# Softmax correction factors moved from ScalarE to GpSimd, and the evacuation of the attention accumulator rebalanced between VectorE and ScalarE

A Trainium2 kernel in raw Bass, reviewed for correctness before it was run.

## The reference

~~~python
import numpy as np
import jax
import jax.numpy as jnp
def _softmax(x, axis=-1):
    return jax.nn.softmax(x, axis=axis)
def _gelu(x):
    return jax.nn.gelu(x, approximate=True)
def _silu(x):
    return jax.nn.silu(x)
def _sigmoid(x):
    return jax.nn.sigmoid(x)
def _layernorm(x, axis=-1, eps=1e-05):
    m = jnp.mean(x, axis=axis, keepdims=True)
    v = jnp.var(x, axis=axis, keepdims=True)
    return (x - m) / jnp.sqrt(v + eps)
def _scatter_add(tgt, idx, src, axis=0):
    return tgt.at[idx].add(src)
def _segment_sum(src, seg, n):
    return jax.ops.segment_sum(src, seg, n)
kernel_name = 'mk_adaln_d1_jaxref_r4_218331'
def setup_inputs(seed: int=0):
    np.random.seed(seed)
    _w = jnp.asarray
    def _L0_attn_setup():
        import jax, jax.numpy as jnp
        import numpy as np
        KEY_DIM = 16
        key = jax.random.key(seed)
        k1, k2, k3, k4, k5 = jax.random.split(key, 5)
        B, N, D, H, KD, VD = (2, 512, 256, 16, 16, 64)
        return {'x': jax.random.normal(k1, (B, N, D), dtype=jnp.float32), 'query_proj': jax.random.normal(k2, (H, KD, D), dtype=jnp.float32) * 0.02, 'key_proj': jax.random.normal(k3, (H, KD, D), dtype=jnp.float32) * 0.02, 'value_proj': jax.random.normal(k4, (H, VD, D), dtype=jnp.float32) * 0.02, 'output_proj': jax.random.normal(k5, (D, H, VD), dtype=jnp.float32) * 0.02}
    _L0_attn_in = _L0_attn_setup()
    def _L0_ffn_setup():
        import jax, jax.numpy as jnp
        import numpy as np
        BLOCK = 16
        _GRID = jnp.array([0.0, 0.5, 1.0, 1.5, 2.0, 3.0, 4.0, 6.0], dtype=jnp.float32)
        _MID = jnp.array([0.25, 0.75, 1.25, 1.75, 2.5, 3.5, 5.0], dtype=jnp.float32)
        def fp4_quant_dequant(x):
            shape = x.shape
            xb = x.reshape(shape[:-1] + (shape[-1] // BLOCK, BLOCK))
            scale = jnp.max(jnp.abs(xb), axis=-1, keepdims=True) / 6.0
            scale = jnp.maximum(scale, jnp.float32(1e-12))
            xn = xb / scale
            idx = jnp.searchsorted(_MID, jnp.abs(xn))
            q = _GRID[idx] * jnp.sign(xn) * scale
            return q.reshape(shape)
        def fp4_linear(x, w):
            xq = fp4_quant_dequant(x)
            wq = fp4_quant_dequant(w)
            return jnp.einsum('bsk,nk->bsn', xq, wq)
        key = jax.random.key(seed)
        k1, k2, k3, k4 = jax.random.split(key, 4)
        H, I = (256, 704)
        x = jax.random.normal(k1, (4, 1024, H), dtype=jnp.float32)
        w_gate = jax.random.normal(k2, (I, H), dtype=jnp.float32) * 0.02
        w_up = jax.random.normal(k3, (I, H), dtype=jnp.float32) * 0.02
        w_down = jax.random.normal(k4, (H, I), dtype=jnp.float32) * 0.02
        return {'x': x, 'w_gate': w_gate, 'w_up': w_up, 'w_down': w_down}
    _L0_ffn_in = _L0_ffn_setup()
    _L0_c = _w((lambda *s: np.random.randn(*s).astype(np.float32) * 0.05)(2, 256))
    _L0_wmod = _w((lambda *s: np.random.randn(*s).astype(np.float32) * 0.05)(256, 6 * 256) * 256 ** (-0.5))
    _d = {'L0_attn_x': _L0_attn_in['x'], 'L0_attn_query_proj': _L0_attn_in['query_proj'], 'L0_attn_key_proj': _L0_attn_in['key_proj'], 'L0_attn_value_proj': _L0_attn_in['value_proj'], 'L0_attn_output_proj': _L0_attn_in['output_proj'], 'L0_ffn_w_gate': _L0_ffn_in['w_gate'], 'L0_ffn_w_up': _L0_ffn_in['w_up'], 'L0_ffn_w_down': _L0_ffn_in['w_down'], 'L0_c': _L0_c, 'L0_wmod': _L0_wmod}
    _x0 = _d['L0_attn_x']
    _d['L0_attn_x'] = jax.random.normal(jax.random.fold_in(jax.random.key(seed), 1), (2, 2048, 256), dtype=_x0.dtype)
    del _x0
    return _d
def reference(L0_attn_x, L0_attn_query_proj, L0_attn_key_proj, L0_attn_value_proj, L0_attn_output_proj, L0_ffn_w_gate, L0_ffn_w_up, L0_ffn_w_down, L0_c, L0_wmod):
    def _L0_attn_ref(x, query_proj, key_proj, value_proj, output_proj):
        import jax, jax.numpy as jnp
        import numpy as np
        KEY_DIM = 16
        q = jnp.einsum('bnd,hkd->bnhk', x, query_proj)
        k = jnp.einsum('bnd,hkd->bnhk', x, key_proj)
        v = jnp.einsum('bnd,hvd->bnhv', x, value_proj)
        sim = jnp.einsum('bnkh,bmhk->bnhm', q, k)
        scale = jnp.asarray(1.0 / np.sqrt(KEY_DIM), dtype=sim.dtype)
        attn = jax.nn.softmax(sim * scale, axis=1)
        o = jnp.einsum('bnhm,bmhv->bnhv', attn, v)
        return jnp.einsum('bnhv,dhv->bnd', o, output_proj)
    def _L0_ffn_ref(x, w_gate, w_up, w_down):
        import jax, jax.numpy as jnp
        import numpy as np
        BLOCK = 16
        _GRID = jnp.array([0.0, 0.5, 1.0, 1.5, 2.0, 3.0, 4.0, 6.0], dtype=jnp.float32)
        _MID = jnp.array([0.25, 0.75, 1.25, 1.75, 2.5, 3.5, 5.0], dtype=jnp.float32)
        def fp4_quant_dequant(x):
            shape = x.shape
            xb = x.reshape(shape[:-1] + (shape[-1] // BLOCK, BLOCK))
            scale = jnp.max(jnp.abs(xb), axis=-1, keepdims=True) / 6.0
            scale = jnp.maximum(scale, jnp.float32(1e-12))
            xn = xb / scale
            idx = jnp.searchsorted(_MID, jnp.abs(xn))
            q = _GRID[idx] * jnp.sign(xn) * scale
            return q.reshape(shape)
        def fp4_linear(x, w):
            xq = fp4_quant_dequant(x)
            wq = fp4_quant_dequant(w)
            return jnp.einsum('bsk,nk->bsn', xq, wq)
        gate = fp4_linear(x, w_gate)
        y = fp4_linear(x, w_up)
        h = jax.nn.silu(gate) * y
        return fp4_linear(h, w_down)
    x = L0_attn_x
    mod = (_silu(L0_c) @ L0_wmod).reshape(L0_c.shape[0], 6, 1, -1)
    sa, ca, ga, sb, cb, gb = (mod[:, 0], mod[:, 1], mod[:, 2], mod[:, 3], mod[:, 4], mod[:, 5])
    ga = (2 * (ga >= 0) - 1) * jnp.maximum(jnp.abs(ga), 0.25)
    gb = (2 * (gb >= 0) - 1) * jnp.maximum(jnp.abs(gb), 0.25)
    h = _layernorm(x, axis=-1) * (1 + ca) + sa
    x = x + ga * _L0_attn_ref(h, L0_attn_query_proj, L0_attn_key_proj, L0_attn_value_proj, L0_attn_output_proj)
    h = _layernorm(x, axis=-1) * (1 + cb) + sb
    x = x + gb * _L0_ffn_ref(h, L0_ffn_w_gate, L0_ffn_w_up, L0_ffn_w_down)
    return x
_drawn_inputs = setup_inputs
def setup_inputs(seed=0):
    import zlib
    import numpy as np
    out = dict(_drawn_inputs(seed))
    spreads = {}
    factors = {'L0_attn_query_proj': 8.0,
     'L0_attn_key_proj': 8.0,
     'L0_attn_value_proj': 8.0,
     'L0_attn_output_proj': 8.0,
     'L0_ffn_w_gate': 7.731,
     'L0_ffn_w_up': 7.375,
     'L0_ffn_w_down': 7.314,
     'L0_c': 7.198,
     'L0_wmod': 7.369}
    for name, (base, spread) in spreads.items():
        noise = np.random.default_rng([zlib.crc32(name.encode()), seed]).standard_normal(out[name].shape)
        drawn = base * np.exp(spread * noise) if base else spread * noise
        out[name] = jnp.asarray(drawn.astype(out[name].dtype))
    for name, factor in factors.items():
        out[name] = (out[name] * factor).astype(out[name].dtype)
    return out
~~~

## The kernel before

This version passed the check below.

Parts that the change does not touch are left out, as marked.

~~~python
import concourse.bass as bass
from concourse import mybir
from contextlib import ExitStack
F32 = mybir.dt.float32
F16 = mybir.dt.float16
BF16 = mybir.dt.bfloat16
I32 = mybir.dt.int32
F32R = mybir.dt.float32r
ALU = mybir.AluOpType
ACT = mybir.ActivationFunctionType
AX = mybir.AxisListType
B, N, D, H, VD, F = 2, 2048, 256, 16, 64, 704
HV = H * VD
P = 128
NT = N // P
EPS = 1e-5
BELOW_ONE = 1.0 - 2.0 ** -24
SNAP = 1.5 * 2.0 ** 22
EXPONENT = 0x7F800000
SQUARE = (2.0 ** 23 / 12.0) ** 0.5
FLOOR = 5461.0 * 1024.0
LEAST = 1e-30
GROUP = 4
NG = NT // GROUP
JT = H * NT
JG = JT // GROUP
UNITS = 2 * JT
LAG = 7
ERING = 8
EARLY = 9
FCH = 6
TILES = B * NT
QUADS = TILES // GROUP
V_AT, E_AT = 98272, 163808
WV_AT, WO_AT, OST_AT, VP_AT, WGU_AT, WQ_AT, WK_AT = 90080, 81888, 73696, 67552, 56288, 54240, 52192
HI_AT, ST_AT = 48096, 35808
class Tally:
    def __init__(self, sem, step=1):
        self.sem, self.step = sem, step
    def past(self, k):
        return self.sem, self.step * (k + 1)
# ... lines 42 to 47 left out
def bank_uses():
    tables, lasts = [], []
    for b in range(B):
        early = [("qk", (b * NG + g) * 4 + r) for g in range(NG) for r in range(4)]
        early += [("v", 2 * b * NT + n) for n in range(8)]
        early += [("rows", n) for n in range(2)] if b == 0 else []
        early += [("v", 2 * b * NT + n) for n in range(8, 2 * EARLY)]
        early += [("gu", n) for n in range(6)] if b == 0 else [("dn", n) for n in range(4)]
        order = [(use, t % 4) for t, use in enumerate(early)]
        order += [(("v", 2 * b * NT + n), 2 + n % 2) for n in range(2 * EARLY, 2 * NT)]
        table, last = {}, [None] * 4
        for use, q in order:
            table[use] = (q, last[q])
# ... lines 61 to 64 left out
def adaln_block(nc, x, cT, wmod, wq, wk, wv, wo, wgu, wd, out):
    ctx = ExitStack()
    with ctx:
        def sb(name, shape, dt=F32):
            return ctx.enter_context(nc.sbuf_tensor(name, shape, dt))
        def place(name, shape, at, dt=F32):
            return nc.alloc_sbuf_tensor_at(name, shape, dt, offset=at)
        def tally(name, step=1):
            return Tally(ctx.enter_context(nc.semaphore(name)), step)
        def own(name):
            return Own(ctx.enter_context(nc.semaphore(name)))
        pe, act, dve, pool, sp = nc.tensor, nc.scalar, nc.vector, nc.gpsimd, nc.sync
        qk_d = nc.dram_tensor("qk_parts", [B, 2, 2, 256, N], F16).ap()
        o_d = nc.dram_tensor("o_heads", [B, 2, HV, N], F32).ap()
        rows_d = nc.dram_tensor("mod_rows", [4, B, D], F32).ap()
# ... lines 80 to 94 left out
        cb1 = sb("cb1", [P, B, D])
        a1 = sb("a1", [P, 2, B])
        sa = sb("sa", [P, 2, B])
        most = sb("most", [P, 2, 2, B])
        bound = sb("bound", [P, 2, 2, B])
        even = sb("even", [P, 2, 2, B])
        ident = sb("ident", [P, P])
        ost = place("ost", [P, 1024], OST_AT)
        ost_hi = place("ost_hi", [P, 1024], OST_AT + 4096, F32R)
        vp = place("vp", [P, 3, GROUP, 2, VD], VP_AT)
        nm = sb("nm", [P, 4, GROUP, 2])
        ssum = sb("ssum", [P, 4, GROUP, 2])
        dlt = sb("dlt", [P, 4, GROUP, 2])
        cor = sb("cor", [P, 4, GROUP, 2])
        wsum = sb("wsum", [P, 4, GROUP, 2])
        tot = sb("tot", [P, 4, GROUP])
        rtot = sb("rtot", [P, 4, GROUP])
        mone = sb("mone", [P, GROUP])
        fac = sb("fac", [P, 4, GROUP, 2])
        st6 = sb("st6", [P, NG, GROUP, 6])
        mv = sb("mv", [P, NG, GROUP, 2])
        ve = sb("ve", [P, NG, GROUP])
        rstd = sb("rstd", [P, NG, GROUP])
        mhalf = sb("mhalf", [P, GROUP])
        quarter4 = sb("quarter4", [P, 2, B])
        sc4 = sb("sc4", [P, 4, 2, B])
        qs = sb("qs", [P, 3, 88])
        constants = sb("constants", [P, 2])
        epsilon, zero = constants[:, 0:1], constants[:, 1:2]
        shifts = sb("shifts", [P, 4])
        nmean, shift = shifts[:, 0:2], shifts[:, 2:4]
        slot = [ctx.enter_context(nc.psum_tensor(f"slot{i}", [P, 1024], F32)) for i in range(3)]
        acc = ctx.enter_context(nc.psum_tensor("acc", [P, 1024], F32))
        quarter = [slot[2][:, 0:512], slot[2][:, 512:1024], acc[:, 0:512], acc[:, 512:1024]]
        def region(tensor, at, *shape):
            size = 1
            for s in shape:
# ... lines 132 to 189 left out
        gu = [slot[0], slot[1]]
        tp = slot[2]
        proj = [slot[i][:, 0:D] for i in range(3)] + [acc[:, 0:D]] * (TILES - 3)
        def down_at(i):
            return acc[:, 512:512 + D] if i + 1 < TILES else acc[:, 0:D]
        def mix_range(i):
            return 0 if 0 <= i - 3 < TILES else F, F + D if 0 <= i - 1 < TILES else F
        got_c, got_mod, got_mod2 = tally("got_c", 16), tally("got_mod", 16), tally("got_mod2", 16)
        got_qkw, got_wv, got_wo = tally("got_qkw", 32), tally("got_wv", 16), tally("got_wo", 16)
        got_gu, got_wd, rows_out, got_rows = tally("got_gu", 16), tally("got_wd", 32), tally("rows_out", 16), tally("got_rows", 64)
        got_x = [tally(f"got_x{g}", 16) for g in range(NG)]
        part_out = [[tally(f"part_out{p}_{r}", 16) for r in range(4)] for p in range(2)]
        stack_in = [tally(f"stack_in{s}", 128) for s in range(2)]
        o_out = tally("o_out", 64)
        o_in = [tally(f"o_in{s}", 32) for s in range(2)]
        x_in = [tally(f"x_in{s}", 16) for s in range(2)]
        out_out = [tally(f"out_out{s}", 16) for s in range(3)]
        made_ident, made_half, rstd_made, wv_low = tally("made_ident"), tally("made_half"), tally("rstd_made"), tally("wv_low")
        diff_made, vp_made = tally("diff_made"), tally("vp_made")
        wsq_made, root_made = tally("wsq_made"), tally("root_made")
        wo_split, wd_folded, spread = tally("wo_split"), tally("wd_folded"), tally("spread")
        head_split = tally("head_split")
        input_made, in_scaled, hid_scaled = tally("input_made"), tally("in_scaled"), tally("hid_scaled")
        pool_own = own("pool_own")
        c_exp, wqk_high, wv_high, tok_out = tally("c_exp"), tally("wqk_high"), tally("wv_high"), tally("tok_out")
        part_high, v_act, gu_turned = tally("part_high"), tally("v_act"), tally("gu_turned")
        dn_turned, exped, cor_made, took_high = tally("dn_turned"), tally("exped"), tally("cor_made"), tally("took_high")
        wgu_high, wdb_high, xq_high, hq_high = tally("wgu_high"), tally("wdb_high"), tally("xq_high"), tally("hq_high")
        silu_made, mix_squared, zx_made = tally("silu_made"), tally("mix_squared"), tally("zx_made")
        c_silu, mod_cols, xn_made, var_made = tally("c_silu"), tally("mod_cols"), tally("xn_made"), tally("var_made")
        part_low, wqk_low, tok_low, v_dve = tally("part_low"), tally("wqk_low"), tally("tok_low"), tally("v_dve")
        most_made, ratio_made, even_made = tally("most_made"), tally("ratio_made"), tally("even_made")
        rows_read, rows_made, gu_quant, dn_quant = tally("rows_read"), tally("rows_made"), tally("gu_quant"), tally("dn_quant")
        maxed, took_low = tally("maxed"), tally("took_low")
        wgu_low, wdb_low, x2_made, moments = tally("wgu_low"), tally("wdb_low"), tally("x2_made"), tally("moments")
        var2_made, hid_mul, out_made = tally("var2_made"), tally("hid_mul"), tally("out_made")
        mix_normal, mix_added, mix_snapped = tally("mix_normal"), tally("mix_added"), tally("mix_snapped")
        xq_low, hq_low = tally("xq_low"), tally("hq_low")
        dve_own = own("dve_own")
        mod_mm, rows_mm, tok_turned, qk_mm = tally("mod_mm"), tally("rows_mm"), tally("tok_turned"), tally("qk_mm")
        v_mm, gu_turn, dn_turn, scored = tally("v_mm"), tally("gu_turn"), tally("dn_turn"), tally("scored")
        half_attended = tally("half_attended")
        attended, bound_mm, proj_mm, x_turned = tally("attended"), tally("bound_mm"), tally("proj_mm"), tally("x_turned")
        gate_mm, up_mm, h_turned, down_mm = tally("gate_mm"), tally("up_mm"), tally("h_turned"), tally("down_mm")
        rstd2_made = tally("rstd2_made")
        uses, last_uses = bank_uses()
        def quarter_read(use):
# ... lines 237 to 239 left out
            if kind == "v":
                return v_dve.past(n // 2) if n % 2 else v_act.past(n // 2)
            if kind == "rows":
                return rows_read.past(n)
            if kind == "gu":
                return gu_turned.past(n)
            return dn_turned.past((0, 2, 3, 5)[n])
        def quarter_of(b, kind, n):
            return quarter[uses[b][kind, n][0]]
# ... lines 249 to 256 left out
        def load_stack(b, h):
            s = h % 2
            if h >= 2:
                sp.wait_ge(*scored.past(b * UNITS + 2 * ((h - 2) * NT + NT - 1) + 1))
            rows = slice(h * 16, h * 16 + 16)
            q, k = qk_d[b, 0, :, rows, :], qk_d[b, 1, :, rows, :]
# ... lines 263 to 269 left out
        def store_head(b, h):
            sp.wait_ge(*head_split.past(4 * (b * H + h) + 3))
            for part, src in enumerate((ost_hi[:, :].bitcast(F32), ost[:, :])):
                for half in range(2):
                    sp.dma_start(o_d[b, part, h * VD:(h + 1) * VD, half * 1024:(half + 1) * 1024],
                                 src[half * VD:(half + 1) * VD, :]).then_inc(o_out.sem, 16)
        def load_heads(u):
            b, r = divmod(u, NT // 2)
# ... lines 278 to 288 left out
        def sync_program():
# ... lines 290 to 297 left out
            for b in range(B):
# ... lines 299 to 318 left out
                for j in range(JT + LAG):
# ... lines 320 to 326 left out
                    if j == JT - 8 and b + 1 < B:
                        sp.wait_ge(*vp_made.past(b * JG + JG - 4))
                        for g in range(NG):
                            load_x(b + 1, g)
                    if j in (JT - 8, JT - 4) and b == B - 1:
                        q = (j - JT + 8) // 4
                        sp.wait_ge(*vp_made.past(b * JG + JG - 4 + q))
                        load_heads(q)
                    if j == JT and b == B - 1:
                        sp.wait_ge(*vp_made.past(b * JG + JG - 2))
                        for q in range(2):
                            load_tokens(q)
# ... lines 339 to 365 left out
        def turn_tokens(b, g):
# ... lines 367 to 370 left out
            elif b:
                pe.wait_ge(*exped.past(b * UNITS - 1))
            elif g == 1:
                pe.wait_ge(*ratio_made.past(0))
# ... lines 375 to 381 left out
        def take_quarter(b, kind, n):
# ... lines 383 to 387 left out
            elif b and q < 2:
                pe.wait_ge(*exped.past(b * UNITS - 1))
            elif b:
                pe.wait_ge(*(took_low if q == 2 else took_high).past(b * H - 1))
            return quarter[q]
        def bounds():
# ... lines 394 to 440 left out
        def prepare_pe(b):
# ... lines 442 to 464 left out
            else:
                turn_gate_up()
        def scores(b, j, half):
            h, i = divmod(j, NT)
            u = 2 * j + half
# ... lines 470 to 472 left out
            if u >= 3:
                pe.wait_ge(*exped.past(b * UNITS + u - 3))
            elif s < 2:
                pe.wait_ge(*tok_out.past(b * NG + 2 + s))
# ... lines 477 to 485 left out
        def attend(b, n):
# ... lines 487 to 491 left out
            if step == 0 and gi == 0:
                pe.wait_ge(*vp_made.past(b * JG + g))
            if step == 0 and i == 0 and h:
                pe.wait_ge(*took_low.past(b * H + h - 1))
                pe.wait_ge(*took_high.past(b * H + h - 1))
            elif step == 0 and i == 0:
                for q in range(2, 4):
# ... lines 499 to 513 left out
        def project(i):
# ... lines 515 to 520 left out
            if i < 3:
                pe.wait_ge(*exped.past(B * UNITS - 1))
            elif i == 3:
                pe.wait_ge(*took_low.past(B * H - 1))
            else:
                pe.wait_ge(*x2_made.past(i - 1))
            products(proj[i], [(o_r[:, u % 2, 1, c, r * P:(r + 1) * P], o_r[:, u % 2, 0, c, r * P:(r + 1) * P],
                                wo_lo[b][:, c, :], wo_hi[b][:, c, :]) for c in range(8)]).then_inc(proj_mm.sem)
        def turn_x(i):
# ... lines 530 to 532 left out
            else:
                pe.wait_ge(*took_high.past(B * H - 1))
            for k in range(2):
                mm = pe.transpose(acc[:, 768 + k * P:768 + (k + 1) * P],
# ... lines 537 to 558 left out
        def gate_up(i):
# ... lines 560 to 566 left out
            for w in range(2):
                for c in range(2):
                    n0 = w * F + c * 352
                    mm = products(gu[w][:, c * 512:c * 512 + 352],
                                  [(xqT_lo[:, i % 2, k, :], xqT_hi[:, i % 2, k, :], wgu_lo[:, k, n0:n0 + 352],
                                    wgu_hi[k][:, n0:n0 + 352]) for k in range(2)])
                mm.then_inc((up_mm if w else gate_mm).sem)
        def tensor_program():
            pe.wait_ge(*made_ident.past(1))
# ... lines 576 to 621 left out
        def high(dst, src):
            return act.copy(dst, src)
        def take_tokens(b, g):
            z = slot[g % 2]
# ... lines 626 to 644 left out
        def take_values_act(b, i):
# ... lines 646 to 653 left out
            if b == 0 and i == 12:
                act.wait_ge(*rows_out.past(0))
            act.copy(v_sb[:, i * HV:i * HV + 512], quarter_of(b, "v", 2 * tile)).then_inc(v_act.sem)
        def prepare_act(b):
            if b == 0:
# ... lines 659 to 663 left out
                take_tokens(0, 0)
            else:
                act.wait_ge(*attended.past(b * JT - 1))
            for g in range(NG):
# ... lines 668 to 678 left out
            if b == 0:
                for n in range(6):
                    k, lo = n // 3, n % 3 * 4
                    m = min(4, 11 - lo)
                    act.wait_ge(*gu_turn.past(n))
                    act.copy(wguT[:, k, lo * P:(lo + m) * P], quarter_of(b, "gu", n)[:, 0:m * P]).then_inc(gu_turned.sem)
            else:
                for n in range(4):
                    dt, lo = n // 2, (0, 4)[n % 2]
                    o = quarter_of(b, "dn", n)
                    act.wait_ge(*dn_turn.past(n))
                    for j, r, c in ((0, P, 4),) if lo == 0 else ((0, P, 1), (1, VD, 1)):
                        act.copy(wdT[0:r, lo + j:lo + j + c, dt * P:(dt + 1) * P],
                                 o[0:r, j * P:(j + c) * P].rearrange("p (a b) -> p a b", b=P)).then_inc(dn_turned.sem)
        def exponent(b, j, half):
            g, i = divmod(j, GROUP)
            u = 2 * j + half
            act.wait_ge(*maxed.past(b * UNITS + u))
            if half == 0 and j >= ERING:
                act.wait_ge(*attended.past(b * JT + j - ERING))
            act.activation(e_v[:, j % ERING, half * 1024:(half + 1) * 1024], slot[u % 3][:, :], ACT.Exp,
                           bias=nm[:, g % 4, i, half:half + 1], accum_out=ssum[:, g % 4, i, half:half + 1]).then_inc(exped.sem)
        def attend_act(b):
            act.wait_ge(*v_mm.past(2 * (b * NT + EARLY) - 1))
            for p in range(2):
                for r in range(4):
                    act.wait_ge(*part_out[p][r].past(b * NG // 2 + 1))
            for j in range(JT + LAG):
                jv = j - LAG
                if j == ERING - 2:
                    act.wait_ge(*v_mm.past(2 * (b * NT + 3 * GROUP) - 1))
                if j == ERING - 1:
                    act.wait_ge(*v_mm.past(2 * (b * NT + NT) - 1))
                if b + 1 < B and j in (JT + 4, JT + 6):
                    take_tokens(b + 1, (j - JT) // 2 - 2)
                for half in range(2):
                    if half == 1 and jv >= 0 and jv % NT == NT - 1:
                        h = jv // NT
                        act.wait_ge(*attended.past(b * JT + jv))
                        if b * H + h >= 1:
                            act.wait_ge(*o_out.past(b * H + h - 1))
                        act.copy(ost[:, 512:1024], acc[:, 512:1024]).then_inc(took_high.sem)
                    if j < JT:
                        exponent(b, j, half)
                    if half == 0 and j % GROUP == 0 and GROUP <= j <= JT:
                        g = j // GROUP - 1
                        act.wait_ge(*diff_made.past(b * JG + g))
                        act.activation(cor[:, g % 4], dlt[:, g % 4], ACT.Exp).then_inc(cor_made.sem)
                if j < NT - EARLY:
                    take_values_act(b, EARLY + j)
                if j == JT + 2 and b == B - 1:
                    act.wait_ge(*vp_made.past(B * JG - 1))
                    for k in range(2):
                        high(wgu_hi[k][:, :], wguT[:, k, :]).then_inc(wgu_high.sem)
                    stretch(0)
                    square(1)
                    stretch(1)
        def split_down_act(b):
            act.wait_ge(*wd_folded.past(b * FCH + FCH - 1))
            high(wdb_hi[b][:, :, :], wdb[b][:, :, :]).then_inc(wdb_high.sem)
        def square(i):
            lo, hi = mix_range(i)
            act.wait_ge(*mix_normal.past(i - 1))
            act.activation(mix_sq[:, lo:hi], mix_n[:, lo:hi], ACT.Square, scale=SQUARE).then_inc(mix_squared.sem)
        def stretch(i):
            act.wait_ge(*rstd2_made.past(i))
# ... lines 745 to 748 left out
        def take_x(i):
            act.wait_ge(*x_turned.past(i))
            if i >= 2:
                act.wait_ge(*up_mm.past(i - 2))
            high(xqT_hi[:, i % 2].rearrange("p a b -> p (a b)"), acc[:, 768:1024]).then_inc(xq_high.sem)
        def take_h(i):
            act.wait_ge(*h_turned.past(i))
# ... lines 756 to 764 left out
        def scalar_program():
            act.dma_start(sc4[:, 0], cT).then_inc(got_c.sem, 16)
            act.dma_start(wm[:, :, 0:512], wm_d[:, :, 0:512]).then_inc(got_mod.sem, 16)
            act.wait_ge(*got_c.past(0))
            act.activation(sc4[:, 1], sc4[:, 0], ACT.Exp, scale=-1.0).then_inc(c_exp.sem)
            for b in range(B):
                prepare_act(b)
# ... lines 772 to 794 left out
        def stats(b, g):
# ... lines 796 to 801 left out
            settle(ins)
            dve.tensor_scalar(ve[:, g, :], mv[:, g, :, 1], EPS, None, ALU.add).then_inc(var_made.sem)
        def normalise(b, g):
            dve.wait_ge(*rstd_made.past(b * NG + g))
# ... lines 806 to 814 left out
        def weight_step(b, n):
            part, s = divmod(n, 9)
            nb = 44 if b else 88
            src = wd_r[part] if b else wgu_r.rearrange("p t d -> p (t d)")[:, part * 1408:(part + 1) * 1408]
            xn, big = w_xn[:, 0:nb * 16], w_big[:, 0:nb * 16]
            amax, scale, inv = qs[:, 0, 0:nb], qs[:, 1, 0:nb], qs[:, 2, 0:nb]
# ... lines 821 to 839 left out
            elif s == 7:
                ins = dve.tensor_tensor(xn, xn, big, ALU.subtract)
            else:
                dve.tensor_tensor(blocks(src), blocks(xn), wide(scale, nb), ALU.mult).then_inc((dn_quant if b else gu_quant).sem)
                return
            settle(ins)
        def mod_rows_dve():
            for n in range(2):
                o = quarter_of(0, "rows", n)[0:B]
                dve.wait_ge(*rows_mm.past(n))
                if n == 0:
                    dve.tensor_copy(mrow[0:B, 1, :], o[:, 256:512])
                    src, gate = o[:, 0:256], mrow[0:B, 0, :]
                else:
                    dve.tensor_scalar(mrow[0:B, 2, :], o[:, 0:256], 1.0, None, ALU.add)
                    src, gate = o[:, 256:512], mrow[0:B, 3, :]
                sign, size = tmp[0:B, 0, :], tmp[0:B, 1, :]
                settle(dve.tensor_scalar(sign, src, 0.0, 2.0, ALU.is_ge, ALU.mult))
                dve.scalar_tensor_tensor(size, sign, -1.0, src, ALU.add, ALU.mult).then_inc(rows_read.sem)
                dve.wait_ge(*rows_read.past(n))
                settle(dve.tensor_scalar(size, size, 0.25, None, ALU.max))
                dve.scalar_tensor_tensor(gate, sign, -1.0, size, ALU.add, ALU.mult).then_inc(rows_made.sem)
                dve.wait_ge(*rows_made.past(n))
        def level():
            dve.wait_ge(*bound_mm.past(0))
            settle(dve.tensor_scalar(bound[:, :, :, :], slot[1][:, 0:8].rearrange("p (o r b) -> p o r b", r=2, b=B),
                                     LEAST, None, ALU.max))
            settle(dve.reciprocal(even[:, 1], bound[:, 1]))
            dve.tensor_tensor(bound[:, 0], bound[:, 0], even[:, 1], ALU.mult).then_inc(ratio_made.sem)
            dve.wait_ge(*root_made.past(0))
            settle(dve.tensor_scalar(bound[:, 0].bitcast(I32), bound[:, 1].bitcast(I32), EXPONENT, None, ALU.bitwise_and))
            dve.reciprocal(even[:, 1], bound[:, 0])
            dve.tensor_scalar(even[:, 0], bound[:, 0], 0.25, None, ALU.mult).then_inc(even_made.sem)
            dve.wait_ge(*even_made.past(0))
        def part_dve(b, g, r):
# ... lines 875 to 890 left out
        def prepare_dve(b):
# ... lines 892 to 916 left out
            for i in range(EARLY):
                take_values_dve(b, i)
                if b == 0 and i == 3:
                    mod_rows_dve()
                for s in range(step, min(step + 2, 18)):
                    weight_step(b, s)
                step += 2
        def maximum(b, j, half):
            g, i = divmod(j, GROUP)
            u = 2 * j + half
            dve.wait_ge(*scored.past(b * UNITS + u))
            dve.tensor_reduce(nm[:, g % 4, i, half:half + 1], slot[u % 3][:, :], AX.X, ALU.max, negate=True).then_inc(maxed.sem)
        def attend_dve(b):
            for j in range(JT + LAG):
                jv = j - LAG
                for half in range(2):
                    if j < JT:
                        maximum(b, j, half)
                if jv >= 0 and jv % NT == NT - 1:
                    h = jv // NT
                    dve.wait_ge(*attended.past(b * JT + jv))
                    if b * H + h >= 1:
                        dve.wait_ge(*o_out.past(b * H + h - 1))
                    dve.tensor_copy(ost[:, 0:512], acc[:, 0:512]).then_inc(took_low.sem)
                if j < NT - EARLY:
                    take_values_dve(b, EARLY + j)
                if j == JT + 2 and b + 1 < B:
                    stats(b + 1, 0)
                    stats(b + 1, 1)
                    normalise(b + 1, 0)
                    normalise(b + 1, 1)
                    stats(b + 1, 2)
                    low_tokens(b + 1, 0)
                    stats(b + 1, 3)
                    normalise(b + 1, 2)
                if j == JT + 6 and b + 1 < B:
                    low_tokens(b + 1, 1)
                    normalise(b + 1, 3)
                if j == JT + 2 and b == B - 1:
                    dve.wait_ge(*wgu_high.past(1))
                    dve.wait_ge(*attended.past(B * JT - 5))
                    dve.wait_ge(*got_rows.past(0))
# ... lines 959 to 982 left out
        def mix_normalise(i):
# ... lines 984 to 988 left out
            if hi > F:
                dve.wait_ge(*input_made.past(i - 1))
            settle(dve.tensor_reduce(amax, blocks(mix[:, lo:hi]), AX.X, ALU.max, apply_absolute_value=True))
            if i >= 2:
                dve.wait_ge(*in_scaled.past(min(i - 2, TILES - 1)))
            if i >= 4:
                dve.wait_ge(*hid_scaled.past(i - 4))
            settle(dve.tensor_scalar(scale, amax, 1.0 / 6.0, 1e-12, ALU.mult, ALU.max))
            settle(dve.reciprocal(inv, scale))
            dve.scalar_tensor_tensor(blocks(mix_n[:, lo:hi]), blocks(mix[:, lo:hi]), BELOW_ONE, wide(inv, b1 - b0),
# ... lines 999 to 1007 left out
        def low_x(i):
            dve.wait_ge(*xq_high.past(i))
            low(dve, xqT_lo[:, i % 2].rearrange("p a b -> p (a b)"), acc[:, 768:1024],
                xqT_hi[:, i % 2].rearrange("p a b -> p (a b)")).then_inc(xq_low.sem)
        def low_h(i):
# ... lines 1013 to 1023 left out
        def vector_program():
            dve.wait_ge(*got_c.past(0))
            dve.wait_ge(*c_exp.past(0))
            settle(dve.tensor_scalar(sc4[:, 2], sc4[:, 1], 1.0, None, ALU.add))
            settle(dve.reciprocal(sc4[:, 3], sc4[:, 2]))
            dve.tensor_tensor(sc4[:, 1], sc4[:, 0], sc4[:, 3], ALU.mult).then_inc(c_silu.sem)
# ... lines 1030 to 1033 left out
            dve.tensor_scalar(a1[:, :, :], slot[2][:, 4:8].rearrange("p (k b) -> p k b", b=B),
                              1.0, None, ALU.add).then_inc(mod_cols.sem)
            dve.wait_ge(*mod_cols.past(0))
            dve.scalar_tensor_tensor(most[:, 0], a1[:, :, :], float(D), a1[:, :, :], ALU.mult, ALU.mult)
# ... lines 1038 to 1064 left out
        def inverse_root(b, g):
            pool.wait_ge(*var_made.past(b * NG + g))
            if b == 0 and g == 0:
                pool.wait_ge(*made_half.past(0))
            pool.tensor_tensor(rstd[:, g, :], ve[:, g, :], mhalf[:, :], ALU.pow).then_inc(rstd_made.sem)
        def fold_wo(b, c):
            if b == 0 and c == 0:
                pool.wait_ge(*got_wo.past(0))
                pool.wait_ge(*got_rows.past(0))
            w = wo_s if b else wo_x
            sem, n = pool_own.next()
            pool.tensor_tensor(w[:, c, :], wo_s[:, c, :], ga[:, b, :], ALU.mult).then_inc(sem)
# ... lines 1077 to 1081 left out
        def split_head(b, h, p):
            if p == 0:
                pool.wait_ge(*took_low.past(b * H + h))
                pool.wait_ge(*took_high.past(b * H + h))
            part = slice(p * 256, (p + 1) * 256)
            sem, n = pool_own.next()
            pool.tensor_copy(ost_hi[:, part], ost[:, part]).then_inc(sem)
            pool.wait_ge(sem, n)
            low(pool, ost[:, part].bitcast(F32R), ost[:, part], ost_hi[:, part]).then_inc(head_split.sem)
        def fold_wd(b, c):
            if b == 0 and c == 0:
                pool.wait_ge(*dn_turned.past(5))
            pool.tensor_tensor(wdb[b][:, c, :], wdT[:, c, :], gb[:, b, :], ALU.mult).then_inc(wd_folded.sem)
        def prepare_pool(b):
            if b == 0:
                inverse_root(0, 1)
                pool.wait_ge(*ratio_made.past(0))
                pool.tensor_tensor(bound[:, 1], bound[:, 0], quarter4[:, :, :], ALU.pow).then_inc(root_made.sem)
                for g in range(2, NG):
                    inverse_root(b, g)
                pool.wait_ge(*wv_high.past(0))
                for k in range(2):
                    for c in range(0, HV, 256):
                        ins = low(pool, wv_lo[:, k, c:c + 256], wv_s[:, k, c:c + 256], wv_hi[:, k, c:c + 256])
                ins.then_inc(wv_low.sem)
        def attend_pool(b):
            for j in range(JT + LAG):
                g = j // GROUP - 1
                s = g % 4
                if j % GROUP == 0 and GROUP <= j <= JT:
                    pool.wait_ge(*cor_made.past(b * JG + g))
                    sem, n = pool_own.next()
                    pool.tensor_tensor(wsum[:, s], cor[:, s], ssum[:, s], ALU.mult).then_inc(sem)
                    pool.wait_ge(sem, n)
                    sem, n = pool_own.next()
                    pool.tensor_tensor(tot[:, s, :], wsum[:, s, :, 0], wsum[:, s, :, 1], ALU.add).then_inc(sem)
                    pool.wait_ge(sem, n)
                    sem, n = pool_own.next()
                    pool.tensor_tensor(rtot[:, s, :], tot[:, s, :], mone[:, :], ALU.pow).then_inc(sem)
                    pool.wait_ge(sem, n)
                    h, i0 = divmod(GROUP * g, NT)
                    sem, n = pool_own.next()
                    pool.tensor_tensor(fac[:, s], cor[:, s], rtot[:, s, :].unsqueeze(2).to_broadcast([P, GROUP, 2]),
                                       ALU.mult).then_inc(sem)
                    pool.wait_ge(sem, n)
                    if g >= 3:
                        pool.wait_ge(*attended.past(b * JT + GROUP * (g - 3) + GROUP - 1))
                    if h == 0:
                        pool.wait_ge(*v_act.past(b * NT + i0 + GROUP - 1))
                        pool.wait_ge(*v_dve.past(b * NT + i0 + GROUP - 1))
                    if g == 0:
                        pool.wait_ge(*(dn_quant if b else gu_quant).past(1))
                    pool.tensor_tensor(
                        vp[:, g % 3],
                        v_v[:, i0:i0 + GROUP, h * VD:(h + 1) * VD].unsqueeze(2).to_broadcast([P, GROUP, 2, VD]),
                        fac[:, s].unsqueeze(3).to_broadcast([P, GROUP, 2, VD]), ALU.mult).then_inc(vp_made.sem)
                if j % GROUP == GROUP - 1 and j < JT:
                    g, s = j // GROUP, j // GROUP % 4
                    pool.wait_ge(*maxed.past(b * UNITS + 2 * j + 1))
                    if g >= 4:
                        pool.wait_ge(*cor_made.past(b * JG + g - 4))
                    pool.tensor_tensor(dlt[:, s, :, 0], nm[:, s, :, 1], nm[:, s, :, 0], ALU.subtract)
                    sem, n = pool_own.next()
                    pool.tensor_tensor(dlt[:, s, :, 1], nm[:, s, :, 0], nm[:, s, :, 1], ALU.subtract).then_inc(sem)
                    pool.wait_ge(sem, n)
                    pool.tensor_scalar(dlt[:, s], dlt[:, s], 0.0, None, ALU.min).then_inc(diff_made.sem)
                if j == JT + 2 and b + 1 < B:
                    for g in range(NG):
                        inverse_root(b + 1, g)
                h, i = divmod(j, NT)
                if j < JT and h and i in (9, 10, 13, 14):
                    split_head(b, h - 1, (9, 10, 13, 14).index(i))
                if b == B - 1 and i in (1, 2, 5, 6):
                    k = 4 * h + (1, 2, 5, 6).index(i)
                    if 4 <= k < 4 + FCH:
                        fold_wd(0, k - 4)
                    if 36 <= k < 52:
                        fold_wo(*divmod(k - 36, 8))
                if j == JT + 2 and b == B - 1:
                    inverse_root2(0)
                    inverse_root2(1)
                    spread_input(0)
                    scale_mix(1)
                    spread_input(1)
# ... lines 1166 to 1168 left out
        def inverse_root2(i):
# ... lines 1170 to 1177 left out
            sem, n = pool_own.next()
            pool.tensor_tensor(rstd[:, i % 2, 0:1], ve[:, i % 2, 0:1], mhalf[:, 0:1], ALU.pow).then_inc(sem)
            pool.wait_ge(sem, n)
            pool.tensor_tensor(shift[:, t], nmean[:, t], rstd[:, i % 2, 0:1], ALU.mult).then_inc(rstd2_made.sem)
# ... lines 1182 to 1190 left out
            pool.wait_ge(*mix_snapped.past(i - 1))
            if i >= 5:
                pool.wait_ge(*h_turned.past(i - 5))
            if hi > F:
                if i >= 3:
                    pool.wait_ge(*x_turned.past(i - 3))
                pool.tensor_tensor(blocks(mix_q[:, i % 2, F:hi]), blocks(mix_n[:, F:hi]), wide(qs[:, 1, 44:60], 16),
                                   ALU.mult).then_inc(in_scaled.sem)
            if lo == 0:
                pool.tensor_tensor(blocks(mix_q[:, i % 2, 0:F]), blocks(mix_n[:, 0:F]), wide(qs[:, 1, 0:44], 44),
                                   ALU.mult).then_inc(hid_scaled.sem)
        def gpsimd_program():
            pool.memset(ident[:, :], 0.0).then_inc(made_ident.sem)
            pool.wait_ge(*made_ident.past(0))
            pool.affine_select(out=ident[:, :], in_=ident[:, :], compare_op=ALU.not_equal, fill=1.0, base=0,
                               pattern=[[-1, P]], channel_multiplier=1).then_inc(made_ident.sem)
            pool.memset(quarter4[:, :, :], -0.25)
            pool.memset(mone[:, :], -1.0)
            pool.memset(epsilon, EPS)
            pool.memset(zero, 0.0)
            pool.memset(wdT[:, FCH - 1, :], 0.0)
            pool.memset(mhalf[:, :], -0.5).then_inc(made_half.sem)
            inverse_root(0, 0)
            for b in range(B):
                prepare_pool(b)
                attend_pool(b)
            pool.wait_ge(*attended.past(B * JT - 1))
            inverse_root2(2)
            for i in range(2, TILES + 3):
                if i < TILES:
                    spread_input(i)
                scale_mix(i)
                if i + 1 < TILES:
                    inverse_root2(i + 1)
                if 4 <= i < 4 + FCH:
                    fold_wd(1, i - 4)
                if 5 <= i < 9:
# ... lines 1228 to 1233 left out
_OUT = (B * N, D)
def kernel(**inputs):
# ... lines 1236 to 1253 left out
    for name, v in laid.items():
        v = _np.ascontiguousarray(v)
        arrays[f"in_{name}"] = v
        args.append(nc.dram_tensor(f"in_{name}", v.shape, _mybir.dt.from_np(v.dtype), kind="ExternalInput").ap())
    args.append(nc.dram_tensor("out_0", _OUT, _mybir.dt.float32, kind="ExternalOutput").ap())
# ... lines 1259 to 1262 left out
~~~

## The change

The correction `cor = exp(dlt)` that merges the two half-row softmax maxima is now computed on GpSimd as a power of e, with the exponent clamped so that the result stays a normal fp32. ScalarE therefore no longer stops once per group to wait for `diff_made`. GpSimd takes its ordering on the row sums directly from `exped`, and from a small trailing copy, `summed`, at the end of a batch. With ScalarE relieved, it also takes over a quarter of each head's accumulator copy: VectorE copies columns 0–255 and ScalarE copies 256–1023, one after the other where they share a bank.

~~~diff
--- before.py
+++ after.py
@@ -19,8 +19,10 @@
 EXPONENT = 0x7F800000
 SQUARE = (2.0 ** 23 / 12.0) ** 0.5
 FLOOR = 5461.0 * 1024.0
 LEAST = 1e-30
+EULER = 2.718281828459045
+LEAST_EXP = -87.33654
 GROUP = 4
 NG = NT // GROUP
 JT = H * NT
 JG = JT // GROUP
@@ -109,8 +111,10 @@
         wsum = sb("wsum", [P, 4, GROUP, 2])
         tot = sb("tot", [P, 4, GROUP])
         rtot = sb("rtot", [P, 4, GROUP])
         mone = sb("mone", [P, GROUP])
+        euler = sb("euler", [P, GROUP, 2])
+        sums_last = sb("sums_last", [P, 2])
         fac = sb("fac", [P, 4, GROUP, 2])
         st6 = sb("st6", [P, NG, GROUP, 6])
         mv = sb("mv", [P, NG, GROUP, 2])
         ve = sb("ve", [P, NG, GROUP])
@@ -204,17 +208,17 @@
         o_in = [tally(f"o_in{s}", 32) for s in range(2)]
         x_in = [tally(f"x_in{s}", 16) for s in range(2)]
         out_out = [tally(f"out_out{s}", 16) for s in range(3)]
         made_ident, made_half, rstd_made, wv_low = tally("made_ident"), tally("made_half"), tally("rstd_made"), tally("wv_low")
-        diff_made, vp_made = tally("diff_made"), tally("vp_made")
+        diff_made, vp_made, cor_made = tally("diff_made"), tally("vp_made"), tally("cor_made")
         wsq_made, root_made = tally("wsq_made"), tally("root_made")
         wo_split, wd_folded, spread = tally("wo_split"), tally("wd_folded"), tally("spread")
         head_split = tally("head_split")
         input_made, in_scaled, hid_scaled = tally("input_made"), tally("in_scaled"), tally("hid_scaled")
         pool_own = own("pool_own")
         c_exp, wqk_high, wv_high, tok_out = tally("c_exp"), tally("wqk_high"), tally("wv_high"), tally("tok_out")
         part_high, v_act, gu_turned = tally("part_high"), tally("v_act"), tally("gu_turned")
-        dn_turned, exped, cor_made, took_high = tally("dn_turned"), tally("exped"), tally("cor_made"), tally("took_high")
+        dn_turned, exped, summed, took_high = tally("dn_turned"), tally("exped"), tally("summed"), tally("took_high")
         wgu_high, wdb_high, xq_high, hq_high = tally("wgu_high"), tally("wdb_high"), tally("xq_high"), tally("hq_high")
         silu_made, mix_squared, zx_made = tally("silu_made"), tally("mix_squared"), tally("zx_made")
         c_silu, mod_cols, xn_made, var_made = tally("c_silu"), tally("mod_cols"), tally("xn_made"), tally("var_made")
         part_low, wqk_low, tok_low, v_dve = tally("part_low"), tally("wqk_low"), tally("tok_low"), tally("v_dve")
@@ -716,15 +720,16 @@
                         h = jv // NT
                         act.wait_ge(*attended.past(b * JT + jv))
                         if b * H + h >= 1:
                             act.wait_ge(*o_out.past(b * H + h - 1))
-                        act.copy(ost[:, 512:1024], acc[:, 512:1024]).then_inc(took_high.sem)
+                        act.copy(ost[:, 512:1024], acc[:, 512:1024])
+                        act.wait_ge(*took_low.past(b * H + h))
+                        act.copy(ost[:, 256:512], acc[:, 256:512]).then_inc(took_high.sem)
                     if j < JT:
                         exponent(b, j, half)
-                    if half == 0 and j % GROUP == 0 and GROUP <= j <= JT:
-                        g = j // GROUP - 1
-                        act.wait_ge(*diff_made.past(b * JG + g))
-                        act.activation(cor[:, g % 4], dlt[:, g % 4], ACT.Exp).then_inc(cor_made.sem)
+                if j == JT:
+                    act.wait_ge(*exped.past((b + 1) * UNITS - 1))
+                    act.copy(sums_last[:, :], ssum[:, (JG - 1) % 4, GROUP - 1, :]).then_inc(summed.sem)
                 if j < NT - EARLY:
                     take_values_act(b, EARLY + j)
                 if j == JT + 2 and b == B - 1:
                     act.wait_ge(*vp_made.past(B * JG - 1))
@@ -936,9 +941,9 @@
                     h = jv // NT
                     dve.wait_ge(*attended.past(b * JT + jv))
                     if b * H + h >= 1:
                         dve.wait_ge(*o_out.past(b * H + h - 1))
-                    dve.tensor_copy(ost[:, 0:512], acc[:, 0:512]).then_inc(took_low.sem)
+                    dve.tensor_copy(ost[:, 0:256], acc[:, 0:256]).then_inc(took_low.sem)
                 if j < NT - EARLY:
                     take_values_dve(b, EARLY + j)
                 if j == JT + 2 and b + 1 < B:
                     stats(b + 1, 0)
@@ -1108,8 +1113,12 @@
             for j in range(JT + LAG):
                 g = j // GROUP - 1
                 s = g % 4
                 if j % GROUP == 0 and GROUP <= j <= JT:
+                    if j < JT:
+                        pool.wait_ge(*exped.past(b * UNITS + 2 * j))
+                    else:
+                        pool.wait_ge(*summed.past(b))
                     pool.wait_ge(*cor_made.past(b * JG + g))
                     sem, n = pool_own.next()
                     pool.tensor_tensor(wsum[:, s], cor[:, s], ssum[:, s], ALU.mult).then_inc(sem)
                     pool.wait_ge(sem, n)
@@ -1137,15 +1146,15 @@
                         fac[:, s].unsqueeze(3).to_broadcast([P, GROUP, 2, VD]), ALU.mult).then_inc(vp_made.sem)
                 if j % GROUP == GROUP - 1 and j < JT:
                     g, s = j // GROUP, j // GROUP % 4
                     pool.wait_ge(*maxed.past(b * UNITS + 2 * j + 1))
-                    if g >= 4:
-                        pool.wait_ge(*cor_made.past(b * JG + g - 4))
                     pool.tensor_tensor(dlt[:, s, :, 0], nm[:, s, :, 1], nm[:, s, :, 0], ALU.subtract)
                     sem, n = pool_own.next()
                     pool.tensor_tensor(dlt[:, s, :, 1], nm[:, s, :, 0], nm[:, s, :, 1], ALU.subtract).then_inc(sem)
                     pool.wait_ge(sem, n)
-                    pool.tensor_scalar(dlt[:, s], dlt[:, s], 0.0, None, ALU.min).then_inc(diff_made.sem)
+                    pool.tensor_scalar(dlt[:, s], dlt[:, s], 0.0, LEAST_EXP, ALU.min, ALU.max).then_inc(diff_made.sem)
+                    pool.wait_ge(*diff_made.past(b * JG + g))
+                    pool.tensor_tensor(cor[:, s], euler[:, :, :], dlt[:, s], ALU.pow).then_inc(cor_made.sem)
                 if j == JT + 2 and b + 1 < B:
                     for g in range(NG):
                         inverse_root(b + 1, g)
                 h, i = divmod(j, NT)
@@ -1205,8 +1214,9 @@
             pool.affine_select(out=ident[:, :], in_=ident[:, :], compare_op=ALU.not_equal, fill=1.0, base=0,
                                pattern=[[-1, P]], channel_multiplier=1).then_inc(made_ident.sem)
             pool.memset(quarter4[:, :, :], -0.25)
             pool.memset(mone[:, :], -1.0)
+            pool.memset(euler[:, :, :], EULER)
             pool.memset(epsilon, EPS)
             pool.memset(zero, 0.0)
             pool.memset(wdT[:, FCH - 1, :], 0.0)
             pool.memset(mhalf[:, :], -0.5).then_inc(made_half.sem)
~~~

## The check

The check is the build for the chip, then a run in the instruction-level simulator with its race detector on. The run must end, and the outputs must be finite and agree with the reference within bounds. The ways it can end:

A. it passes
B. a data race: two accesses to the same memory (SBUF, PSUM or DRAM) that nothing orders, a PSUM bank conflict among them
C. a semaphore race: a wait that different increments can meet, or an increment or clear that is not ordered with a wait and can change what the wait sees
D. deadlock or hang: instructions wait on each other for ever, whether the build finds the cycle, the simulator stops, or the run times out
E. NaN or inf turns up in an output or on the way
F. wrong values: finite, but they differ from the reference by more than the check allows
G. a read of memory that was never written or still holds another tile's data, or an access out of bounds
H. the build refuses the kernel: no space, an operand or instruction that the hardware rules do not allow, or a check of the builder such as low-precision accumulation
I. the chip stops the program with an error

## The review, before the run

**Row sums.** At `j = 4(g+1)` the pool waits for `exped.past(b * UNITS + 2 * j)`. That is one unit past the last exponent of group g, so it gives the same position on ScalarE that the old `cor_made` gave. At `j == JT` it waits for `summed`, which is incremented once per batch behind all 512 exponents. `sums_last` is never read, which is harmless.

**Slot reuse without `diff_made`.**
- `ssum[g % 4]`: ScalarE at j=4g waits for `attended(4g-8)`. That needs `vp_made(g-2)`, which follows the pool's read of group g-4. Safe.
- `nm[g % 4]`: the VectorE write at j=4g needs `scored(8g)`, then `exped(8g-3)`, then `attended(4g-10)`, then `vp_made(g-3)`. That lies behind `dlt(g-3)`. Safe.
- Across batches, `prepare_act(1)` waits for `attended.past(b * JT - 1)`. Safe.
- `dlt` and `cor` now belong to the pool alone, and `diff_made` and `cor_made` are each waited for before the next read.

**Deadlock.** Exponent (j, 0) needs attention tile j-8, in group j/4-2. The pool waiting there is about to make group j/4-1, so there is no cycle.

**Numerics.** The operand order `euler ** dlt` matches `ve ** mhalf`. The clamp keeps the result just above 2^-126. Rounding e to fp32 costs about 3e-8·|dlt| in relative terms. `euler` is set before `made_half`, like `mone`.

**Space.** The new tensors hold 40 bytes of data per partition below `ST_AT`. The slack cannot be seen, so some risk remains.

**Accumulator evacuation.** The meaning of two semaphores changed here, so each of their waiters has to be checked. `took_low` used to mean that `acc[:, 0:512]`, one whole PSUM bank, had been read. It now means only that columns 0–255 have been read. Columns 256–511 are read later by ScalarE, after `act.wait_ge(*took_low.past(b * H + h))`, and are announced by `took_high`.
- ScalarE against VectorE in the shared bank: ordered by that wait. Safe.
- `split_head` waits for both. Safe.
- `attend` for the next head waits for both. Safe.
- `ost` overwrite: both engines still wait for `o_out`. Safe.
- `take_quarter` does not wait for both: `pe.wait_ge(*(took_low if q == 2 else took_high).past(b * H - 1))`. Quarter 2 is `acc[:, 0:512]`.

For b=1, `bank_uses` gives the first four uses, `("qk", 16 + r)`, quarters 0 to 3 with no earlier use in the batch. The r=2 product therefore waits only for `took_low` ≥ 16. ScalarE's last copy of `acc[:, 256:512]` also starts only after `took_low` reaches 16. PE's write and ScalarE's read both follow the same increment, and neither waits for the other.

A path through other waits was sought:
- `exped.past(b * UNITS - 1)` precedes the copy.
- `take_tokens(1, 0)` and `take_tokens(1, 1)` run at JT+4 and at the top of JT+6. The copy comes in half 1 of JT+6, so their `tok_out` precedes it.
- The `tok_low` increments rest on those.
- Quarter 3 does wait for `took_high`, but it is taken after quarter 2.

Quarters 0 and 1 probably delay PE long enough that the values come out right, but delay is not order. The addresses overlap directly. The Trainium skill's PSUM page (PSUM — Partial Sum Buffer) also makes concurrent access by two engines to one bank and quadrant an error.

`project(3)` has the same stale assumption. It waits for `took_low.past(B * H - 1)` and then writes `acc[:, 0:D]`, in the bank ScalarE may still be reading. It is safe only if an earlier `turn_x` has already waited for `took_high`.

The least trusted place is `take_quarter` for quarter 2 at the start of batch 1.

Chances: A 9%, B 81%, C 2%, D 2%, E 1%, F 2%, G 1%, H 2%, I 0%.

Forecast: B

## The result

The version failed with a data race.

~~~text
PsumBankConflict: PSUM bank conflict (core 0): PE WRITE(acc) and the earlier Activation READ(acc) both use PSUM bank 6, partitions 0-31, and nothing orders them: the earlier instruction is Activation instruction #615 and engine PE is only synchronized with Activation instructions through #609. Two engines may not access one 2048-byte PSUM bank within the same 32-partition quadrant at the same time, reads included and whether or not their bytes overlap (here partitions 0-127 on Activation and 0-127 on PE): the bank is one single-ported RAM per partition and the hardware does not arbitrate. On trn2 the NEFF runs to completion and NRT reports TRAINIUM_NC_ERROR_TYPE_PSUM_COLLISION (NRT_EXEC_COMPLETED_WITH_ERR, code 1004), a colliding read can return corrupted data and a colliding Activation or DVE write is mostly dropped; measured for every pairing of a PE write, an Activation read or write and a DVE read or write in one block, clean across quadrants and across banks. Order the two with a semaphore wait, or put them on different banks. (neuron-cc's scheduler fences such pairs, in a pass concourse does not run; Tile serializes the accesses to each PSUM bank.)
Prior Instruction I-15633 : ACT TensorCopy wait:S[took_low]>=16 out=[dt.float32@ost_60_set+256:[[1024, 128], [1, 256]]] in=[dt.float32@acc_set+256:[[1024, 128], [1, 256]]]  update:S[took_high]++1
Current Instruction I-6189 :  PE Matmult wait:S[took_low]>=16 out=[dt.float32@acc_set:[[1024, 128], [1, 512]]] in=[dt.float32r@hT_hi0_68_set:[[1024, 128], [1, 512]], dt.float32r@wk_hi_54_set:[[512, 128], [1, 128]]] start_tensor_calc=True stop_tensor_calc=False tile_size=(128, 128) tile_position=(0, 0) 
~~~

## The repair

A later version passed the same check. Against the failing version:

~~~diff
--- before.py
+++ after.py
@@ -386,19 +386,19 @@
         def take_quarter(b, kind, n):
             q, before = uses[b][kind, n]
             if before:
                 pe.wait_ge(*quarter_read(before))
             elif b == 0 and q < 2:
                 pe.wait_ge(*mod_cols.past(0))
             elif b and q < 2:
                 pe.wait_ge(*exped.past(b * UNITS - 1))
             elif b:
-                pe.wait_ge(*(took_low if q == 2 else took_high).past(b * H - 1))
+                pe.wait_ge(*took_high.past(b * H - 1))
             return quarter[q]
         def bounds():
             pe.wait_ge(*wsq_made.past(0))
             pe.wait_ge(*most_made.past(0))
             for o in range(2):
                 for r in range(2):
                     at = 4 * o + 2 * r
                     for k in range(2):
                         mm = pe.matmul(slot[1][:, at:at + 2], wsq[o][:, k, r * P:(r + 1) * P], most[:, 0, k, :],
@@ -519,19 +519,19 @@
             u, r = divmod(i, 2)
             b = i // NT
             if r == 0:
                 pe.wait_ge(*o_in[u % 2].past(u // 2))
             if i % NT == 0:
                 pe.wait_ge(*wo_split.past(8 * b + 7))
             if i < 3:
                 pe.wait_ge(*exped.past(B * UNITS - 1))
             elif i == 3:
-                pe.wait_ge(*took_low.past(B * H - 1))
+                pe.wait_ge(*took_high.past(B * H - 1))
             else:
                 pe.wait_ge(*x2_made.past(i - 1))
             products(proj[i], [(o_r[:, u % 2, 1, c, r * P:(r + 1) * P], o_r[:, u % 2, 0, c, r * P:(r + 1) * P],
                                 wo_lo[b][:, c, :], wo_hi[b][:, c, :]) for c in range(8)]).then_inc(proj_mm.sem)
         def turn_x(i):
             pe.wait_ge(*in_scaled.past(i))
             if i:
                 pe.wait_ge(*xq_low.past(i - 1))
             else:
~~~

## Which parts matter

Each of these was run through the same check:

- only the part of the repair at lines 395 to 395 (from `pe.wait_ge(*(took_low if q == 2 else took_high).past(b * H - 1))`) of the failing version: passed the check
- only the part of the repair at lines 528 to 528 (from `pe.wait_ge(*took_low.past(B * H - 1))`) of the failing version: failed with a data race, as before

## Why

**The fault.** The change narrowed what one semaphore means and left its waiters on PE as they were. Before, VectorE ran `dve.tensor_copy(ost[:, 0:512], acc[:, 0:512]).then_inc(took_low.sem)`. `took_low` therefore said that the whole first bank of `acc` had been read. After, VectorE copies only columns 0–255 before that increment. ScalarE reads columns 256–511 of the same bank later:

`act.wait_ge(*took_low.past(b * H + h))`
`act.copy(ost[:, 256:512], acc[:, 256:512]).then_inc(took_high.sem)`

The bank's last reader is now announced by `took_high`, but `take_quarter` still chose `(took_low if q == 2 else took_high)`. Quarter 2 is `acc[:, 0:512]`.

**The counts.** For the last head of batch 0, `b * H + h` is 15, so ScalarE's second copy waits for `took_low` ≥ 16. In batch 1 the early list starts with `("qk", 16 + r)`, placed on quarters 0 to 3 with no earlier use. The r=2 product takes quarter 2 and waits on `took_low.past(1 * 16 - 1)`, which is also ≥ 16. Both instructions in the message carry `wait:S[took_low]>=16`. One increment meets both waits, and neither instruction waits for the other.

**No other path closes the gap.** The last head is copied when `jv` = JT-1, that is at j = JT+6 in half 1. `take_tokens(1, 0)` and `take_tokens(1, 1)` stand earlier in ScalarE's program, at JT+4 and at the top of JT+6. The last exponents stand earlier still. Waits of PE on these results prove nothing about the copy. This fits the tool's statement that PE is synchronized with Activation only through #609 while the read is #615. The three slots of two banks each come first, so `acc` starts at bank 6, the bank named.

It is more than a shared bank. The matmul writes `acc` columns 0–511 with `start_tensor_calc=True`, over the very columns ScalarE reads.

**The repair.** The line that counts is `pe.wait_ge(*took_high.past(b * H - 1))` in `take_quarter`. `took_high` is incremented by the copy of columns 256–511. That copy itself waited for `took_low`, so VectorE's read of columns 0–255 is behind it too. It also follows the copy of columns 512–1023 in ScalarE's order, so quarter 3 stays covered. This is a real cure: the matmul can no longer start before every reader of the bank has finished. The run with only this part passed.

The second edit, in `project`, was run alone and failed as before. It is neither needed nor sufficient for this check. Before it, `project(3)` waited on `took_low` and wrote `acc[:, 0:D]`, which shares the bank with the late copy, yet the check raised nothing there once line 395 was repaired. `turn_x` for i = 0 waits on `took_high.past(B * H - 1)`, and an earlier place in PE's program would supply the order. Most of `tensor_program` is left out, so which wait supplies it is not settled. The edit makes the wait state its own condition.

The move of `cor` to GpSimd, the `exped` and `summed` waits, and the clamp have nothing to do with the failure. They are unchanged in the version that passed.

## On a chip

It could do harm on a chip. The Trainium skill's PSUM page says two engines on one bank and quadrant at once are not arbitrated: the run ends with a collision error, and colliding reads mostly return wrong data. By the code, a matmul that ran ahead of the copy would also replace the head's values in columns 256–511; whether chip timing brings the two together is not run.

## The review in hindsight

The review named the right letter and the instruction pair the tool reported. The deciding step was "The meaning of two semaphores changed here, so each of their waiters has to be checked." It then went through the waiters one by one, reached `take_quarter`, and counted both sides to `took_low` ≥ 16. It closed the alternative routes by placing the last exponents and `take_tokens` before the copy at JT+6, so that neither `exped` nor `tok_out` could order the two.

It treated `project(3)` as conditional on `turn_x` and not as a second certain fault. The runs of parts fit that, without showing which wait protects `project(3)`: repairing `take_quarter` alone passed.

One remark had no support: "Quarters 0 and 1 probably delay PE long enough that the values come out right". Nothing printed gives those times. The forecast did not rest on it.

## What to carry to other kernels

When part of a buffer's read moves from one engine to another, a semaphore that meant "this bank is free" may now mean "half of it is free". List every wait on it and ask which instruction is now the last reader of the bank. A new writer must be ordered after every reader of the bank, the moved one included. If the writer and the last reader both wait on the same earlier increment and nothing else orders them, they race.
